# A change to a kernel

A Trainium2 kernel in raw Bass. Each change is traced through the code before it is run; then its result is given, and at the end why.

## The inputs

From the reference program:

~~~python
kernel_name = 'mk_gnn_ffn_d2_gnn_r16_7f3113'
~~~

The reference program's inputs, by name, type and shape:

~~~text
x: float32 [6250, 256]
src: int32 [106250]
dst: int32 [106250]
edge_attr_64: float32 [106250, 64]
L0_gnn_Wq: float32 [256, 256]
L0_gnn_bq: float32 [256]
L0_gnn_Wk: float32 [256, 256]
L0_gnn_bk: float32 [256]
L0_gnn_Wv: float32 [256, 256]
L0_gnn_bv: float32 [256]
L0_gnn_Wskip: float32 [256, 256]
L0_gnn_bskip: float32 [256]
L0_gnn_Wgate: float32 [1, 768]
L0_gnn_bgate: float32 [1]
L0_gnn_ln_w: float32 [256]
L0_gnn_ln_b: float32 [256]
L0_gnn_prelu_a: float32 []
L0_ffn_W_gat: float32 [256, 16]
L0_ffn_att_src: float32 [4, 4]
L0_ffn_att_dst: float32 [4, 4]
L0_ffn_b_gat: float32 [16]
L0_ffn_ln_gamma: float32 [16]
L0_ffn_ln_beta: float32 [16]
L0_ffn_W1: float32 [4, 256, 512]
L0_ffn_b1: float32 [4, 512]
L0_ffn_W2: float32 [4, 512, 256]
L0_ffn_b2: float32 [4, 256]
L0_ffn_edge_index: int32 [2, 65536]
L1_gnn_W: float32 [256, 256]
L1_gnn_W_e: float32 [64, 256]
L1_gnn_att_src: float32 [8, 32]
L1_gnn_att_dst: float32 [8, 32]
L1_gnn_att_edge: float32 [8, 32]
L1_gnn_bias: float32 [256]
L1_gnn_gamma: float32 [256]
L1_gnn_beta: float32 [256]
L1_ffn_Wr: float32 [256, 8]
L1_ffn_br: float32 [8]
L1_ffn_W1: float32 [8, 256, 256]
L1_ffn_b1: float32 [8, 256]
L1_ffn_g1: float32 [8, 256]
L1_ffn_be1: float32 [8, 256]
L1_ffn_m1: float32 [8, 256]
L1_ffn_v1: float32 [8, 256]
L1_ffn_W2: float32 [8, 256, 256]
L1_ffn_b2: float32 [8, 256]
L1_ffn_g2: float32 [8, 256]
L1_ffn_be2: float32 [8, 256]
L1_ffn_m2: float32 [8, 256]
L1_ffn_v2: float32 [8, 256]
L1_ffn_Wo: float32 [8, 256, 256]
L1_ffn_bo: float32 [8, 256]
~~~

## The kernel

This version passes the check below. Parts that the changes do not touch are left out, as marked.

~~~python
from contextlib import ExitStack
import numpy as np
import concourse.bass as bass
from concourse import mybir
F32 = mybir.dt.float32
BF16 = mybir.dt.bfloat16
I32 = mybir.dt.int32
ALU = mybir.AluOpType
ACT = mybir.ActivationFunctionType
AX = mybir.AxisListType.X
P = 128
N = 6250
D = 256
NODE_TILES = -(-N // P)
# ... lines 15 to 17 left out
ROWS = TPC * P
# ... lines 19 to 24 left out
U = 4
# ... lines 26 to 31 left out
        self.pairs = -(-self.edge_tiles // 2)
        self.tiles = 2 * self.pairs
# ... lines 34 to 40 left out
GRAPH = EdgeList("g", 106250)
HOP = EdgeList("f", HOPS + NP)
R = 16
ROUNDS = GRAPH.steps // R
RS = R // 2
assert ROUNDS * R == GRAPH.steps and ROUNDS == 58 and GRAPH.stops == GRAPH.real_stops
MASK = P + (P + 1) + P + P
EARLY = P + (P + 1)
class Tally:
    def __init__(self, eng, sem):
        self.eng, self.sem = eng, sem
        self.before, self.per, self.turn, self.here = 0, 0, 0, 0
    def loop(self, turn, per):
        self.before += self.here
        self.turn, self.per, self.here = turn, per, 0
# ... lines 56 to 58 left out
        self.turn, self.per, self.here = 0, 0, 0
# ... lines 60 to 68 left out
        for sem in self.sems:
            self.nc.gpsimd.sem_clear(sem)
            self.nc.release_semaphore(sem)
    def sb(self, name, shape, dt=F32):
        return self.ctx.enter_context(self.nc.sbuf_tensor(f"{self.name}_{name}", shape, dt))
# ... lines 74 to 77 left out
    def sem(self, name):
        self.sems.append(self.nc.alloc_semaphore(f"{self.name}_{name}"))
        return self.sems[-1]
# ... lines 81 to 109 left out
            dve.tensor_scalar(K["minus_col"][:, :], K["pcol"][:, :], -1.0, None, ALU.mult)
# ... lines 111 to 126 left out
def stage_sort(nc, T, K, places):
# ... lines 128 to 130 left out
    NT = NODE_TILES
# ... lines 132 to 158 left out
        loaded = s.sem("loaded")
# ... lines 160 to 311 left out
        self.early = 16 * 16
        self.pair = held("pair", [P, HOP_TILES, 2])
class Scatter:
    B = 8
    def __init__(self, s, places, first, last, loops=False, placed=None):
        self.places, self.loops, self.placed = places, loops, placed
        self.first, self.turns = first, (last - first) // (2 * self.B)
        assert self.turns * 2 * self.B == last - first
        self.pos = s.sb("scatter_pos", [P, 2, self.B], I32)
        self.pair = s.sb("scatter_pair", [P, 2, self.B, 2], I32)
        self.staged = s.sem("scatter_staged")
        self.put = [s.gather_sem("put0"), s.gather_sem("put1")]
    def pool(self, pool, T):
        of, B = self.places, self.B
        loops = NODE_TILES if self.loops else 0
        for c in range(loops):
            pool.indirect_dma_start(out=T["f_pairs"], out_offset=bass.IndirectOffsetOnAxis(ap=of.loop_pos[:, c:c + 1], axis=0),
                                    in_=of.loop_pair[:, c, :], in_offset=None).then_inc(self.put[0], 16)
        with pool.Fori(0, self.turns) as i:
            for h in range(2):
                at = self.first + (2 * i + h) * B
# ... lines 333 to 336 left out
                pool.tensor_copy(self.pos[:, h, :], of.pos[:, bass.ds(at, B)]).then_inc(self.staged, 1)
                pool.wait_ge(self.staged, 2 * i + h + 1)
                pool.nop(nofuse=True)
                for u in range(B):
                    pool.indirect_dma_start(out=T["f_pairs"],
                                            out_offset=bass.IndirectOffsetOnAxis(ap=self.pos[:, h, u:u + 1], axis=0),
                                            in_=self.pair[:, h, u, :], in_offset=None).then_inc(self.put[h], 16)
        for h in range(2):
            pool.wait_ge(self.put[h], 16 * (B * self.turns + loops * (1 - h)))
def stage_split(nc, T, K):
    n = HOP.edge_tiles
    with ExitStack() as ctx:
        s = Scope(nc, ctx, "p")
        pairs = s.sb("pairs", [P, n, 2], I32)
        ends = s.sb("ends", [P, 2, n], I32)
        loaded = s.sem("loaded")
# ... lines 353 to 356 left out
        def _(sp):
            sp.dma_start(pairs[:, :, :], T["f_pairs"].rearrange("(p n) c -> p n c", p=P)).then_inc(loaded, 16)
# ... lines 359 to 363 left out
        def _(dve):
            dve.wait_ge(loaded, 16)
            for k in range(2):
                dve.tensor_copy(ends[:, k, :], pairs[:, :, k]).then_inc(split, 1)
def stage_schedule(nc, T, K, L):
    B, W = L.blocks, L.blocks * P
    with ExitStack() as ctx:
        s = Scope(nc, ctx, "m" + L.name)
        last_i = s.sb("last_i", [P, L.pair_blocks], I32)
        last = s.sb("last", [P, L.pair_blocks])
# ... lines 374 to 387 left out
        i_row = s.sb("i_row", [1, W])
        j_row = s.sb("j_row", [1, W // 2])
# ... lines 390 to 399 left out
        loaded = s.sem("loaded")
# ... lines 401 to 428 left out
        def _(sp):
            sp.wait_ge(filled, 1)
            with nc.allow_non_contiguous_dma(reason="one destination of each pair of tiles"):
                sp.dma_start(last_i[:, 0:full // P], pair_rows[0:full, 2 * P - 1:2 * P].rearrange("(b p) a -> p (b a)", p=P)
                             ).then_inc(loaded, 16)
                sp.dma_start(last_i[0:rest, full // P:full // P + 1], pair_rows[full:L.pairs, 2 * P - 1:2 * P]).then_inc(loaded, 16)
# ... lines 435 to 437 left out
            sp.dma_start(T[L.name + "_i_row"].rearrange("(a s) -> a s", a=1), i_row_i[:, :]).then_inc(stored, 16)
            sp.dma_start(T[L.name + "_j_row"].rearrange("(a s) -> a s", a=1), j_row_i[:, :]).then_inc(stored, 16)
# ... lines 440 to 491 left out
        def _(pe):
# ... lines 493 to 503 left out
            for k in range(2):
                for b in range(B):
                    of = val[:, 0, b, :] if k == 0 else rel[:, b, :]
# ... lines 507 to 510 left out
class Norm:
    def __init__(self, s, turn=True):
# ... lines 513 to 546 left out
    def scalar(self, act, K, c):
        act.wait_ge(self.var_ready, c + 1)
        act.activation(self.sd[:, :], self.mv[:, :, 1], ACT.Sqrt, bias=K["eps"][:, 0:1]).then_inc(self.sd_ready, 1)
# ... lines 550 to 563 left out
def stage_l0_project(nc, T, K, places):
    with ExitStack() as ctx:
# ... lines 566 to 569 left out
        bias = s.sb("bias", [P, 4 * D])
        out = s.sb("out", [P, 2 * TPC, 4 * D])
        pq = s.ps("pq", [P, 2, 2 * 512])
        loaded = s.sem("loaded")
# ... lines 574 to 582 left out
        def _(sp):
            sp.sem_inc(stored, 64)
            n.load(sp, T["x0"], 0)
            for k, m in enumerate(names):
                sp.dma_start(w[:, k, :, :], T["L0_gnn_W" + m].rearrange("(a p) f -> p a f", p=P)).then_inc(loaded, 16)
                sp.dma_start(bias[:, k * D:(k + 1) * D], bcast_rows(T["L0_gnn_b" + m], P)).then_inc(loaded, 16)
# ... lines 589 to 604 left out
        def _(dve):
# ... lines 606 to 610 left out
            def add_bias(c, tiles):
                for t in tiles:
                    dve.wait_ge(projected, TPC * c + t + 1)
                    to = out[:, bass.ds(c % 2 * TPC + t, 1), :].rearrange("p a w -> p (a w)")
                    dve.tensor_tensor(to, pq[:, t % 2, :], bias[:, :], ALU.add).then_inc(biased, 1)
# ... lines 616 to 657 left out
def stage_dot(nc, T, K, L, score):
    H = 4
    STOPS = DEPTH * U // 2
    with ExitStack() as ctx:
# ... lines 662 to 664 left out
        i_row = s.sb("i_row", [1, L.stops], I32)
        spread = s.sb("spread", [P, DEPTH, U * P])
# ... lines 667 to 672 left out
        loaded = s.sem("loaded")
        spread_in = [s.sem(f"spread_in{h}") for h in range(DEPTH)]
# ... lines 675 to 682 left out
        rel_flat = T[L.name + "_rel_rows"].rearrange("s e -> (s e)")
        @block.sync
        def _(sp):
            sp.dma_start(src[:, :], T[L.name + "_src_t"]).then_inc(loaded, 16)
            sp.dma_start(i_row[:, :], T[L.name + "_i_row"][0:L.stops].rearrange("(a s) -> a s", a=1)).then_inc(loaded, 16)
            sp.dma_start(keys[:, :, :], rows_of(T["l0_k"])).then_inc(loaded, 16)
            with sp.Fori(0, L.turns) as i:
                for h in range(DEPTH):
                    g = i * DEPTH + h
                    sp.wait_ge(apart_ready, g + 1)
                    sp.dma_start(spread[:, h, :], rel_flat[bass.ds(g * U * P, U * P)].partition_broadcast(P)
                                 ).then_inc(spread_in[h], 16)
# ... lines 695 to 707 left out
        def _(act):
            act.sem_inc(apart_ready, DEPTH)
            act.sem_inc(hot_ready, DEPTH)
            with act.Fori(0, L.turns) as i:
                for h in range(DEPTH):
                    g = i * DEPTH + h
                    act.wait_ge(spread_in[h], 16 * (i + 1))
                    act.activation(apart[:, h, :], spread[:, h, :], ACT.Abs, bias=K["minus_col"][:, 0:1]).then_inc(apart_ready, 1)
                    act.wait_ge(apart_ready, DEPTH + g + 1)
                    act.wait_ge(keys_out, g + 1)
                    act.activation(hot[:, h, :], apart[:, h, :], ACT.Relu, scale=-1.0, bias=K["ones"][:, 0:1]).then_inc(hot_ready, 1)
# ... lines 719 to 749 left out
def stage_softmax(nc, T, K, L, H, scale, score, places=None):
    B, S = L.blocks, L.steps
    W = B * P
    with ExitStack() as ctx:
# ... lines 754 to 775 left out
        loaded = s.sem("loaded")
# ... lines 777 to 794 left out
        def _(sp):
            for to, of in ((key, "_key_rows"), (rel, "_rel_rows")):
                sp.dma_start(to[:, :, :], T[L.name + of].rearrange("(b s) e -> s b e", s=P)).then_inc(loaded, 16)
# ... lines 798 to 904 left out
        def _(pe):
# ... lines 906 to 924 left out
            for b in range(B):
                for k in range(2):
                    at = (b * 2 + k) * H
# ... lines 928 to 937 left out
def stage_sum(nc, T, K, L, H, W, weight, acc, table):
# ... lines 939 to 942 left out
    with ExitStack() as ctx:
        s = Scope(nc, ctx, "a" + L.name + str(H))
        rel = s.sb("rel", [P, L.steps])
        i_row = s.sb("i_row", [1, L.stops], I32)
# ... lines 947 to 950 left out
        loaded = s.sem("loaded")
# ... lines 952 to 965 left out
        def _(sp):
            sp.dma_start(src[:, :], T[L.name + "_src_t"]).then_inc(loaded, 16)
            sp.dma_start(i_row[:, :], T[L.name + "_i_row"][0:L.stops].rearrange("(a s) -> a s", a=1)).then_inc(loaded, 16)
# ... lines 969 to 998 left out
        def _(dve):
            def weigh(i, h):
                g = i * DEPTH + h
                dve.wait_ge(got_in[h], 16 * U * (i + 1))
                dve.tensor_copy(idx[:, h, :], src[:, bass.ds((g + DEPTH) % (LAST + 1) * U, U)]).then_inc(idx_ready, 1)
                dve.wait_ge(summed, g + 1)
                w = weight[:, bass.ds(g * U, U), :]
                dve.tensor_copy(rhs[:, h, :, W:W + H], w)
                dve.tensor_tensor(rhs[:, h, :, 0:W].rearrange("p u (h c) -> p u h c", h=H),
                                  got[:, h, :, :].rearrange("p u (h c) -> p u h c", h=H),
                                  w.unsqueeze(3).broadcast_to((P, U, H, C)), ALU.mult).then_inc(rhs_ready, 1)
            def tiles_of(i):
                return nc.values_load_multi_w_load_instructions(i_row[0:1, bass.ds(i * STOPS, STOPS)],
                                                                engines=[mybir.EngineType.DVE],
                                                                min_val=0, max_val=NODE_TILES - 1)[1]
# ... lines 1014 to 1056 left out
def over_tiles(ap, tiles=TPC):
# ... lines 1058 to 1063 left out
class EdgeScores:
    L, H, A = GRAPH, 8, 64
    TILES = 8
# ... lines 1067 to 1069 left out
    FULL = GRAPH.edges // (TILES * P)
    assert HALVES * TILES == GRAPH.tiles and FULL == HALVES - 1 and (CHUNKS - 1) * PER < HALVES <= CHUNKS * PER and PER % RING == 0
    def __init__(self, s):
        A, H = self.A, self.H
# ... lines 1074 to 1099 left out
        A, H = self.A, self.H
# ... lines 1101 to 1106 left out
    def load(self, act, T, n, slot):
        rows, to = T["edge_attr_64"], self.attr[:, slot, :, :]
# ... lines 1109 to 1112 left out
        at = self.FULL * self.TILES * P
        whole, odd = divmod(self.L.edges - at, P)
        act.dma_start(to[0:odd, whole, :], rows[at + whole * P:self.L.edges, :]).then_inc(self.odd_in, 16)
        act.wait_ge(self.odd_in, 16)
        act.dma_start(to[:, 0:whole, :], rows[at:at + whole * P, :].rearrange("(u p) a -> p u a", p=P)).then_inc(self.attr_in[slot], 16)
# ... lines 1118 to 1135 left out
    def score(self, pe, n, m):
        pe.wait_ge(self.attr_t_ready, 2 + n + 1)
        pe.wait_ge(self.edge_ready, n + 1)
        w = 2 * self.H
        for k in range(self.TILES // 2):
            mm = pe.matmul(self.p_edge[:, m % 2, k * w:(k + 1) * w], self.attr_t[:, m % 2, k, :], self.ve[:, :], start=True, stop=True)
        mm.then_inc(self.edge_out, 1)
def stage_l0_finish(nc, T, K, sums, places):
    H, W = 4, D
    E = EdgeScores
    with ExitStack() as ctx:
# ... lines 1147 to 1165 left out
        loaded = [s.sem("loaded0"), s.sem("loaded1")]
# ... lines 1167 to 1206 left out
        def _(dve):
# ... lines 1208 to 1212 left out
            def finish(c, h, turn):
                skip, x0, out = slot(skips, c), slot(x0s, c), slot(outs, c)
# ... lines 1215 to 1247 left out
        def _(act):
            def gates(c):
                act.wait_ge(z_ready, c + 1)
                act.activation(gate[:, :], z[:, :], ACT.Sigmoid, bias=g_bias[:, 0:1]).then_inc(gate_ready, 1)
# ... lines 1252 to 1281 left out
def stage_hop_project(nc, T, K):
    H, E = 4, 4
    W = H * E
    with ExitStack() as ctx:
# ... lines 1286 to 1289 left out
        row = s.sb("row", [P, TPC, W + H])
# ... lines 1291 to 1293 left out
        loaded = s.sem("loaded")
# ... lines 1295 to 1300 left out
        def _(sp):
# ... lines 1302 to 1305 left out
            with sp.Fori(0, CHUNKS) as c:
# ... lines 1307 to 1309 left out
                sp.dma_start(chunk_of(T["f_table"], c), row[:, :, :]).then_inc(stored, 16)
# ... lines 1311 to 1358 left out
def stage_masks(nc, T, K, L):
    B, W = L.blocks, L.blocks * P
    with ExitStack() as ctx:
# ... lines 1362 to 1366 left out
        mask = s.sb("mask", [P, B, MASK])
        ends = s.sb("ends", [ROUNDS, 1 + 2 * R])
        link = s.sb("link", [ROUNDS, 2 * R])
        loaded = s.sem("loaded")
# ... lines 1371 to 1377 left out
        def _(sp):
            for to, of in ((key, "_key_rows"), (rel, "_rel_rows")):
                sp.dma_start(to[:, :, :], T[L.name + of].rearrange("(b s) e -> s b e", s=P)).then_inc(loaded, 16)
            sp.wait_ge(filled, 1)
            with nc.allow_non_contiguous_dma(reason="the first and last destination of each step"):
                for k, at in enumerate((0, P - 1)):
                    sp.dma_start(ends[:, 1 + k:1 + 2 * R:2],
                                 key_rows[0:ROUNDS * R, at:at + 1].rearrange("(p r) a -> p (r a)", r=R)).then_inc(ends_in, 16)
                sp.dma_start(ends[1:ROUNDS, 0:1], key_rows[0:(ROUNDS - 1) * R, P - 1:P].rearrange("(p r) a -> p (r a)", r=R)[:, R - 1:R]
# ... lines 1387 to 1389 left out
            sp.dma_start(T[L.name + "_masks"].rearrange("(b s) e -> s b e", s=P), mask[:, :, :]).then_inc(stored, 16)
            sp.wait_ge(stored, 32)
        @block.vector
        def _(dve):
# ... lines 1394 to 1402 left out
            for k, at in enumerate((0, P - 1)):
                to = mask[:, :, EARLY + k * P:EARLY + (k + 1) * P]
                ins = dve.tensor_tensor(to, key[:, :, :], key[:, :, at:at + 1].broadcast_to((P, B, P)), ALU.not_equal)
            dlink.done(ins)
            dve.tensor_scalar(mask[:, :, P + 1:2 * P], mask[:, :, P + 1:2 * P], -BIG, None, ALU.mult)
            dve.tensor_scalar(mask[:, :, EARLY:MASK], mask[:, :, EARLY:MASK], -BIG, None, ALU.mult).then_inc(ready, 1)
# ... lines 1409 to 1411 left out
def stage_l1_edges(nc, T, K, acc):
    L, H, C = GRAPH, 8, 32
    V = C + 1
    WV = H * V
    ROW = WV + H
    NT = NODE_TILES
    B4 = R // U
    SUMS = 4
    assert 3 * RS % SUMS == 0
    with ExitStack() as ctx:
        s = Scope(nc, ctx, "w")
# ... lines 1423 to 1438 stand in the diff
        rel0 = s.sb("rel0", [H, ROUNDS])
        lane_i = s.sb("lane_i", [P, 2], I32)
        lane = s.sb("lane", [P, 2])
# ... lines 1442 to 1458 left out
        of = s.sb("of", [H, 2 * R + 2])
# ... lines 1460 to 1466 left out
        pd = s.ps("pd", [P, 512])
# ... lines 1468 to 1470 left out
        p_one, p_chain, p_tops = px[:, 0:P], px[0:H, P:P + 2 * R], px[:, 2 * P:2 * P + 2 * R]
        p_weight, p_fade = pwf[:, 0:P], pwf[:, P:P + H]
        loaded = s.sem("loaded")
# ... lines 1474 to 1480 stand in the diff
        got_in = [s.gather_sem(f"got_in{k}") for k in range(3)]
        idx_ready = s.sem("idx_ready")
        apart_ready = s.sem("apart_ready")
        spread_apart = s.sem("spread_apart")
        hot_t_ready = s.sem("hot_t_ready")
        expanded = s.sem("expanded")
        dst_taken = s.sem("dst_taken")
        based = s.sem("based")
        one_ready = s.sem("one_ready")
# ... lines 1490 to 1496 stand in the diff
        fade_ready = s.sem("fade_ready")
        fade_mat_ready = s.sem("fade_mat_ready")
        fade_out = s.sem("fade_out")
# ... lines 1500 to 1502 left out
        weights_out = s.sem("weights_out")
        rhs_ready = s.sem("rhs_ready")
        hot_ready = s.sem("hot_ready")
        summed = s.sem("summed")
        added = s.sem("added")
        block = ctx.enter_context(nc.Block())
# ... lines 1509 to 1539 stand in the diff
                sp.dma_start(rel0[:, :], T[L.name + "_rel_rows"][0:L.steps, 0:1].rearrange("(p r) a -> p (r a)", r=R)[:, 0]
# ... lines 1541 to 1561 stand in the diff
            pool.iota(cols_i[:, :], pattern=[[1, P]], base=0, channel_multiplier=0).then_inc(iotas, 1)
            def gather(p, k, free):
                pool.wait_ge(idx_ready, p + 1)
                for b in range(B4):
                    if free:
                        pool.wait_ge(summed, RS * (p - 3) + 2 * b + 2)
# ... lines 1568 to 1577 left out
            gather(ROUNDS - 1, (ROUNDS - 1) % 3, True)
        @block.scalar
        def _(act):
            def make_hot(p, k, b):
                n = p * B4 + b
                if not isinstance(p, int) or n >= 3:
                    act.wait_ge(summed, 2 * n - 4)
                act.activation(hot[:, (k * B4 + b) % 3, :, :], apart[:, k, b * U:(b + 1) * U, :], ACT.Relu, scale=-1.0,
                               bias=K["ones"][:, 0:1]).then_inc(hot_ready, 1)
            def make_apart(p, k, b):
# ... lines 1588 to 1610 stand in the diff
                hot_t_of(0)
                hot_of(-1, 1)
                hot_t_of(1)
                apart_of(0)
                hot_of(-1, 2)
                hot_t_of(2)
                if now_:
                    act.wait_ge(drop_ready, p + 1)
                    act.activation(fade[:, :], drop[:, :], ACT.Exp).then_inc(fade_ready, 1)
                apart_of(1)
                hot_t_of(3)
                hot_of(-1, 3)
                apart_of(2)
# ... lines 1624 to 1641 stand in the diff
            link.done(dve.memset(links[:, :, :], -BIG))
# ... lines 1643 to 1649 stand in the diff
            link.done(split_in_three(dve, link, to_dst[:, :, :], [parts[:, :, k, :] for k in range(3)]))
            dve.sem_inc(parts_ready, 1)
            dve.wait_ge(iotas, 2)
            dve.tensor_scalar(lane_i[:, 0:1], lane_i[:, 0:1], H.bit_length() - 1, None, ALU.arith_shift_right)
            dve.tensor_scalar(lane_i[:, 1:2], lane_i[:, 1:2], H - 1, None, ALU.bitwise_and)
            link.done(dve.tensor_scalar(cols_i[:, :], cols_i[:, :], H - 1, None, ALU.bitwise_and))
            dve.tensor_copy(cols[:, :], cols_i[:, :])
            link.done(dve.tensor_copy(lane[:, :], lane_i[:, :]))
# ... lines 1658 to 1665 stand in the diff
                if isinstance(p, int) and p == 0:
                    dve.wait_ge(edge_in, 16)
                for n in range(RS):
                    ins = dve.tensor_tensor(base[:, 2 * n:2 * n + 2, :], got[:, k, 2 * n:2 * n + 2, WV:ROW],
                                            edge[:, bass.ds(pair[n] * 2, 2), :], ALU.add)
                dve.wait_ge(expanded, B4 * (p + 1))
                dve.tensor_reduce(from_dst[:, :, :], pd[:, 0:R * 3 * H].rearrange("p (r k h) -> p r h k", k=3, h=H), AX, ALU.add
                                  ).then_inc(dst_taken, 1)
                dve.wait_ge(dst_taken, p + 1)
                dve.tensor_tensor(base[:, :, :], base[:, :, :], from_dst[:, :, :], ALU.add).then_inc(based, 1)
                dve.wait_ge(based, p + 1)
                flat = base[:, :, :].rearrange("p r h -> p (r h)")
                dve.scalar_tensor_tensor(one[:, :], flat, 0.2, flat, ALU.mult, ALU.max).then_inc(one_ready, 1)
            def spans(p):
                dve.wait_ge(early_in, 16 * (p + 1))
                dve.wait_ge(one_turned, p + 1)
                link.done(dve.tensor_tensor(now[:, :], p_one, early[:, 0:P], ALU.add))
                dve.tensor_tensor_scan(seg[:, :], early[:, P:2 * P], now[:, :], -BIG, ALU.add, ALU.max)
                link.done(dve.tensor_tensor_scan(bwd[:, ::-1], early[:, P + 1:2 * P + 1][:, ::-1], now[:, ::-1], -BIG, ALU.add, ALU.max))
                dve.tensor_scalar(ends[:, :, 0], diag[:, :], bwd[:, 0:1], None, ALU.mult)
                dve.tensor_scalar(ends[:, :, 1], diag[:, :], seg[:, P - 1:P], None, ALU.mult).then_inc(ends_ready, 1)
                dve.tensor_tensor(tops[:, :], seg[:, :], bwd[:, :], ALU.max).then_inc(early_free, 1)
            def chains(p):
                dve.tensor_copy(of[:, :], links[:, bass.ds(p, 1), :].rearrange("h a n -> h (a n)"))
                dve.wait_ge(chained, p + 1)
                link.done(dve.tensor_copy(chain[:, 1:2 * R + 1], p_chain))
                dve.tensor_tensor_scan(c_left[:, :], of[:, 0:2 * R + 1], chain[:, :], -BIG, ALU.add, ALU.max)
                link.done(dve.tensor_tensor_scan(c_right[:, ::-1], of[:, 1:2 * R + 2][:, ::-1], chain[:, ::-1], -BIG, ALU.add, ALU.max))
# ... lines 1694 to 1699 left out
            def differences(p):
# ... lines 1701 to 1704 left out
                link.done(dve.tensor_tensor(picked[:, :, :], p_tops.rearrange("p (r k) -> p r k", k=2),
                                            diag[:, :].unsqueeze(2).broadcast_to((P, R, 2)), ALU.mult))
                link.done(dve.tensor_reduce(mine[:, :], picked[:, :, :].rearrange("p r k -> p k r"), AX, ALU.add))
                dve.wait_ge(late_in, 16 * (p + 1))
# ... lines 1709 to 1715 stand in the diff
                w = p_weight[:, b * U * H:(b + 1) * U * H].rearrange("p (u h) -> p u h", h=H)
                dve.tensor_tensor(rows, rows, w.unsqueeze(3).broadcast_to((P, U, H, V)), ALU.mult).then_inc(rhs_ready, 1)
            def add(p, k, n, tile):
                g = p * RS + n
                dve.wait_ge(summed, g + 1)
                dve.wait_ge(added, p * (RS + 1) + n + 1)
                to = acc[:, bass.ds(tile, 1), :].rearrange("p a w -> p (a w)")
# ... lines 1723 to 1746 stand in the diff
                    weigh(p - 1, one_back, 1)
                    add(p - 1, one_back, 0, tile[2])
                    add(p - 1, one_back, 1, tile[3])
                if now_:
                    chains(p)
                if behind:
# ... lines 1753 to 1766 stand in the diff
            round_(1, 1, 0, True, True, False)
            done = link.here
            round_(2, 2, 0, True, True, True)
            done = link.here - done
            with dve.Fori(0, 17) as i:
                link.loop(i, 3 * done)
                for k in range(3):
                    round_(3 * i + 3 + k, k, i + 1, True, True, True)
            link.leave(17)
            for p in range(54, ROUNDS):
                round_(p, p % 3, p // 3, True, True, True)
            round_(ROUNDS, ROUNDS % 3, 0, False, True, True)
            round_(ROUNDS + 1, (ROUNDS + 1) % 3, 0, False, False, True)
        @block.tensor
        def _(pe):
            pe.wait_ge(parts_ready, 1)
            def expand(p, b, tile):
                pe.wait_ge(hot_t_ready, p * B4 + b + 1)
                if b == 0 and not (isinstance(p, int) and p == 0):
# ... lines 1786 to 1792 stand in the diff
                pe.wait_ge(rhs_ready, p * B4 + b + 1)
                pe.wait_ge(hot_ready, p * B4 + b + 1)
                for n in range(2 * b, 2 * b + 2):
                    if not isinstance(p, int) or p * RS + n >= SUMS:
                        pe.wait_ge(added, p * (RS + 1) + n - SUMS + 2 + (n - SUMS) // RS)
                    for u in range(2 * n, 2 * n + 2):
                        mm = pe.matmul(pa[:, (k * RS + n) % SUMS, 0:WV], hot[:, (k * B4 + b) % 3, u - b * U, :], got[:, k, u, 0:WV],
                                       start=(u == 2 * n), stop=(u == 2 * n + 1))
                    mm.then_inc(summed, 1)
            def hop(p, b):
# ... lines 1803 to 1811 left out
                else:
                    pe.wait_ge(fade_mat_ready, p + 1)
                    if not isinstance(p, int) or p:
                        pe.wait_ge(rhs_ready, B4 * p)
                    pe.matmul(p_fade, first_hot[:, :], fade_mat[:, :], start=True, stop=True).then_inc(fade_out, 1)
                    pe.wait_ge(exp_ready, p + 1)
# ... lines 1818 to 1824 stand in the diff
                def hop_of(n):
                    if now_:
                        hop(p, n)
                def expand_of(b):
                    if ahead:
                        expand(p + 1, b, tile)
                hop_of(0)
                sums_of(0)
                expand_of(0)
                hop_of(1)
                sums_of(1)
                expand_of(1)
                hop_of(2)
                sums_of(2)
                expand_of(2)
                expand_of(3)
                sums_of(3)
                hop_of(3)
            round_(-1, 2, True, False, False)
            round_(0, 0, True, True, False)
            round_(1, 1, True, True, True)
            with pe.Fori(0, 18) as i:
                for k in range(3):
                    round_(3 * i + 2 + k, (2 + k) % 3, True, True, True)
            round_(56, 2, True, True, True)
            round_(57, 0, False, True, True)
            round_(58, 1, False, False, True)
def stage_hop_sum(nc, T, K, weight, rows, acc):
    L, H, W = HOP, 4, 16
# ... lines 1854 to 1857 left out
    with ExitStack() as ctx:
# ... lines 1859 to 1862 left out
        i_row = s.sb("i_row", [1, L.stops], I32)
# ... lines 1864 to 1867 left out
        loaded = s.sem("loaded")
# ... lines 1869 to 1876 left out
        def _(sp):
            sp.dma_start(rel[:, :], T[L.name + "_rel_t"]).then_inc(loaded, 16)
            sp.dma_start(i_row[:, :], T[L.name + "_i_row"][0:L.stops].rearrange("(a s) -> a s", a=1)).then_inc(loaded, 16)
        @block.scalar
        def _(act):
            act.wait_ge(rel_ready, 1)
            with act.Fori(0, L.turns) as i:
                for h in range(1, DEPTH, 2):
# ... lines 1885 to 1887 left out
                    for u in range(U):
                        act.activation(apart[:, b, u, :], K["frow"][:, :], ACT.Abs, bias=minus_rel[:, bass.ds(g * U + u, 1)]
                                       ).then_inc(apart_ready, 1)
                    act.wait_ge(apart_ready, U * (i * DEPTH // 2 + b + 1))
                    act.activation(hot[:, h, :, :], apart[:, b, :, :], ACT.Relu, scale=-1.0, bias=K["ones"][:, 0:1]
                                   ).then_inc(hot_ready[1], 1)
        @block.vector
        def _(dve):
# ... lines 1896 to 1900 left out
            link.done(dve.tensor_tensor(rows[:, :, :].rearrange("p s (h c) -> p s h c", h=H),
                                        rows[:, :, :].rearrange("p s (h c) -> p s h c", h=H),
                                        weight[:, :, :].unsqueeze(3).broadcast_to((P, L.steps, H, C)), ALU.mult))
# ... lines 1904 to 1913 left out
            with dve.Fori(0, L.turns) as i:
                _, tile = nc.values_load_multi_w_load_instructions(i_row[0:1, bass.ds(i * STOPS, STOPS)],
                                                                   engines=[mybir.EngineType.DVE], min_val=0, max_val=NODE_TILES - 1)
# ... lines 1917 to 1942 left out
def stage_hop_gate(nc, T, K, acc):
    H, E, NT = 4, 4, NODE_TILES
    W = H * E
    with ExitStack() as ctx:
# ... lines 1947 to 1958 left out
        at = s.sb("at", [P, NT, E])
        first = s.sb("first", [P, NT])
# ... lines 1961 to 1964 left out
        loaded = s.sem("loaded")
# ... lines 1966 to 2032 left out
def stage_hop_scores_and_experts(nc, T, K, score, kept):
    L, H, W, KEEP = HOP, 4, 20, 16
    E, F = 4, 2 * D
    FC = F // P
# ... lines 2037 to 2047 left out
    with ExitStack() as ctx:
# ... lines 2049 to 2052 left out
        spread = s.sb("spread", [P, DEPTH, U * P])
# ... lines 2054 to 2057 left out
        i_row = s.sb("i_row", [1, L.stops], I32)
# ... lines 2059 to 2070 left out
        pd = s.ps("pd", [P, 2, 512])
        loaded = s.sem("loaded")
        spread_in = [s.sem(f"spread_in{h}") for h in range(DEPTH)]
# ... lines 2074 to 2092 left out
        rel_flat = T[L.name + "_rel_rows"].rearrange("s e -> (s e)")
        @block.sync
        def _(sp):
# ... lines 2096 to 2098 left out
            sp.dma_start(i_row[:, :], T[L.name + "_i_row"][0:L.stops].rearrange("(a s) -> a s", a=1)).then_inc(loaded, 16)
# ... lines 2100 to 2104 left out
            with sp.Fori(0, CHUNKS) as c:
                for k in range(SLOTS):
                    g, h = c * SLOTS + k, k % DEPTH
                    sp.wait_ge(hot_ready, g + 1)
                    sp.dma_start(spread[:, h, :], rel_flat[bass.ds(g * U * P, U * P)].partition_broadcast(P)
                                 ).then_inc(spread_in[h], 16)
# ... lines 2111 to 2135 left out
        def _(act):
# ... lines 2137 to 2151 left out
            with act.Fori(0, CHUNKS) as c:
                for k in range(SLOTS):
                    g, h = c * SLOTS + k, k % DEPTH
                    act.wait_ge(spread_in[h], 16 * (c * (SLOTS // DEPTH) + k // DEPTH + 1))
                    act.activation(spread[:, h, :], spread[:, h, :], ACT.Abs, bias=K["minus_col"][:, 0:1]).then_inc(apart_ready, 1)
                    act.wait_ge(apart_ready, DEPTH + g + 1)
                    act.wait_ge(dst_out, g + 1)
                    act.activation(hot[:, h, :], spread[:, h, :], ACT.Relu, scale=-1.0, bias=K["ones"][:, 0:1]).then_inc(hot_ready, 1)
                    if k == SLOTS // 2:
                        n.scalar(act, K, c + 1)
                    for kind, e, f in pieces[k]:
                        if kind == "up":
                            act.wait_ge(up, (c * E + e) * FC + f + 1)
                            act.activation(hid[:, e % 2, f, :].rearrange("p (h r) -> p h r", h=2), ph[:, f % 2, :, 0:HALF], ACT.Gelu,
                                           bias=b1[:, e * FC + f:e * FC + f + 1]).then_inc(hid_ready, 1)
# ... lines 2167 to 2210 left out
        def _(pe):
# ... lines 2212 to 2223 left out
            with pe.Fori(0, CHUNKS) as c:
                pe.wait_ge(xt_ready, c + 1)
                for k in range(SLOTS):
                    g, h = c * SLOTS + k, k % DEPTH
                    if h == 0:
                        _, tile = nc.values_load_multi_w_load_instructions(
                            i_row[0:1, bass.ds((c * (SLOTS // DEPTH) + k // DEPTH) * STOPS, STOPS)],
                            engines=[mybir.EngineType.PE], min_val=0, max_val=NODE_TILES - 1)
# ... lines 2232 to 2256 left out
def stage_l1_project(nc, T, K):
    H, E = 8, 4
    V = D // H + 1
    WV = H * V
    with ExitStack() as ctx:
# ... lines 2262 to 2269 left out
        row = s.sb("row", [P, TPC, WV + H])
# ... lines 2271 to 2274 left out
        loaded = s.sem("loaded")
# ... lines 2276 to 2293 left out
        def _(sp):
# ... lines 2295 to 2305 left out
            def back(c):
                sp.wait_ge(src_ready, c + 1)
                sp.dma_start(chunk_of(T["l1_table"], c), row[:, :, :]).then_inc(row_stored, 16)
# ... lines 2309 to 2329 left out
        def _(dve):
# ... lines 2331 to 2346 left out
            def back(c):
# ... lines 2348 to 2352 left out
                dve.tensor_reduce(row[:, :, WV:WV + H], by_head(t1[:, :, :]), AX, ALU.add).then_inc(src_ready, 1)
# ... lines 2354 to 2400 left out
def stage_l1_finish(nc, T, K, sums):
    H, W = 8, D
    V = W // H + 1
    with ExitStack() as ctx:
# ... lines 2405 to 2408 left out
        bias = s.sb("bias", [P, D])
# ... lines 2410 to 2416 left out
        loaded = [s.sem("loaded0"), s.sem("loaded1")]
# ... lines 2418 to 2471 left out
def stage_experts3(nc, T, K):
    E = 8
    BN_EPS = 0.001
    with ExitStack() as ctx:
# ... lines 2476 to 2499 left out
        loaded = s.sem("loaded")
# ... lines 2501 to 2526 left out
        def _(sp):
# ... lines 2528 to 2546 left out
            at = (CHUNKS - 1) * ROWS
            full = (N - at) // P
            acc = acc_of(CHUNKS - 1)
            sp.dma_start(T["out"][at:at + full * P, :].rearrange("(t p) f -> p t f", p=P), acc[:, 0:full, :]).then_inc(stored, 16)
            at += full * P
            sp.dma_start(T["out"][at:N, :], acc[0:N - at, full, :]).then_inc(stored, 16)
# ... lines 2553 to 2622 left out
        def _(act):
            act.wait_ge(var_ready, 1)
            act.activation(sdv[:, :, :], par[:, :, 4, :], ACT.Sqrt, bias=bn_eps[:, 0:1]).then_inc(bn_sd, 1)
# ... lines 2626 to 2637 left out
            def chunk(c, more):
                for k, (layer, e) in enumerate(order):
                    to = (h1, h2)[layer]
                    for f in range(2):
                        act.wait_ge(up, c * PER + 2 * k + f + 1)
                        act.activation(to[:, e % 2, f, :].rearrange("p (h r) -> p h r", h=2), ph[:, f, :, 0:HALF], ACT.Relu,
                                       scale=bn[:, layer, 0, 2 * e + f:2 * e + f + 1],
                                       bias=bn[:, layer, 1, 2 * e + f:2 * e + f + 1]).then_inc(act_done, 1)
# ... lines 2646 to 2657 left out
        def _(pe):
# ... lines 2659 to 2671 left out
            def layer(c, which, e):
# ... lines 2673 to 2675 left out
                of = (xt[:, :, :], h1[:, e % 2, :, :])[which]
# ... lines 2677 to 2683 left out
            def last(c, e):
# ... lines 2685 to 2721 left out
    for L in (GRAPH, HOP):
# ... lines 2723 to 2744 left out
        T[name] = nc.dram_tensor("tmp_" + name, shape, dt).ap()
    with ExitStack() as ctx:
        K = {name: ctx.enter_context(nc.sbuf_tensor("const_" + name, shape, F32)) for name, shape in
             (("frow", [P, P]), ("pcol", [P, 1]), ("minus_col", [P, 1]), ("ident", [P, P]), ("below", [P, P]), ("ones", [P, P]), ("eps", [P, 1]))}
# ... lines 2749 to 2790 left out
~~~

## The check

Each version is built for the chip and then run in the instruction-level simulator with its race detector on. The run must end, and the outputs must be finite and agree with the reference within bounds. A version can fail by a data race, a semaphore race, a deadlock, NaN or inf, wrong values, a read of memory that it has not written, or a refusal by the build. The simulator fills memory that was never written with NaN and refuses most reads of bytes that still belong to an earlier tile.

## Change 1, to the kernel above

~~~diff
--- before.py
+++ after.py
@@ -1423,16 +1423,16 @@
         src = s.sb("src", [P, L.steps], I32)
         rel = s.sb("rel", [P, L.steps])
         i_row = s.sb("i_row", [1, L.stops], I32)
-        j_row = s.sb("j_row", [1, L.stops], I32)
+        ij_row = s.sb("ij_row", [1, ROUNDS + 2, 2 * RS], I32)
         idx = s.sb("idx", [P, 3, R], I32)
         got = s.sb("got", [P, 3, R, ROW])
         edge = s.sb("edge", [P, L.tiles, H])
-        spread = s.sb("spread", [P, 3, U * P])
+        spread = s.sb("spread", [P, B4, U * P])
         to_dst = s.sb("to_dst", [P, NT, H])
         parts = s.sb("parts", [P, NT, 3, H], BF16)
         apart = s.sb("apart", [P, 3, R, P], BF16)
         hot = s.sb("hot", [P, 3, U, P])
-        hot_t = s.sb("hot_t", [P, 2, U * P], BF16)
+        hot_t = s.sb("hot_t", [P, B4, U * P], BF16)
         early = s.sb("early", [P, EARLY])
         late = s.sb("late", [P, 2 * P])
         links = s.sb("links", [H, ROUNDS, 2 * R + 2])
@@ -1474,7 +1474,7 @@
         iotas = s.sem("iotas")
         set_up = s.sem("set_up")
         parts_ready = s.sem("parts_ready")
-        spread_in = [s.sem(f"spread_in{k}") for k in range(3)]
+        spread_in = [s.sem(f"spread_in{b}") for b in range(B4)]
         early_in = s.sem("early_in")
         late_in = s.sem("late_in")
         edge_in = s.sem("edge_in")
@@ -1490,7 +1490,6 @@
         one_turned = s.sem("one_turned")
         ends_ready = s.sem("ends_ready")
         early_free = s.sem("early_free")
-        late_free = s.sem("late_free")
         chained = s.sem("chained")
         tops_ready = s.sem("tops_ready")
         drop_ready = s.sem("drop_ready")
@@ -1509,31 +1508,33 @@
         rel_flat = T[L.name + "_rel_rows"].rearrange("s e -> (s e)")
         WHY = "the numbers of tiles are clamped where they are made"
         DVE, PE = mybir.EngineType.DVE, mybir.EngineType.PE
-        def values(row, at, n, engine):
-            return nc.values_load_multi_w_load_instructions(row[0:1, bass.ds(at, n)], engines=[engine], min_val=0,
-                                                            max_val=(NT if row is i_row else L.pairs) - 1,
+        def values(of, engine):
+            return nc.values_load_multi_w_load_instructions(of, engines=[engine], min_val=0, max_val=L.pairs - 1,
                                                             skip_runtime_bounds_check_because=WHY)[1]
+        def tiles(found):
+            return [nc.s_assert_within(x, 0, NT - 1, skip_runtime_bounds_check_because=WHY) for x in found]
+        def mask_rows(p, a, b):
+            return T[L.name + "_masks"][bass.ds(p * R, R), a:b].unsqueeze(1).broadcast_to((R, H, b - a))
+        def load_masks(dma, p):
+            dma.dma_start(early[:, :], mask_rows(p, 0, EARLY)).then_inc(early_in, 16)
+            dma.dma_start(late[:, :], mask_rows(p, EARLY, MASK)).then_inc(late_in, 16)
         @block.sync
         def _(sp):
-            def spread_rel(p, k, b):
-                m = p * B4 + b
-                if not isinstance(p, int) or m >= 3:
-                    sp.wait_ge(hot_t_ready, m - 2)
-                sp.dma_start(spread[:, (k * B4 + b) % 3, :], rel_flat[bass.ds(m * (U * P), U * P)].partition_broadcast(P)
-                             ).then_inc(spread_in[(k * B4 + b) % 3], 16)
-            def mask_rows(p, a, b):
-                return T[L.name + "_masks"][bass.ds(p * R, R), a:b].unsqueeze(1).broadcast_to((R, H, b - a))
-            def early_masks(p):
-                sp.dma_start(early[:, :], mask_rows(p, 0, EARLY)).then_inc(early_in, 16)
-            def late_masks(p):
-                sp.dma_start(late[:, :], mask_rows(p, EARLY, MASK)).then_inc(late_in, 16)
-            spread_rel(0, 0, 0)
-            spread_rel(0, 0, 1)
-            spread_rel(0, 0, 2)
+            def spread_rel(p):
+                for b in range(B4):
+                    if not isinstance(p, int):
+                        sp.wait_ge(hot_t_ready, (p - 1) * B4 + b + 1)
+                    sp.dma_start(spread[:, b, :], rel_flat[bass.ds((p * B4 + b) * (U * P), U * P)].partition_broadcast(P)
+                                 ).then_inc(spread_in[b], 16)
             sp.dma_start(src[:, :], T[L.name + "_src_t"]).then_inc(loaded, 16)
             sp.dma_start(rel[:, :], T[L.name + "_rel_t"]).then_inc(loaded, 16)
-            for row, name in ((i_row, "_i_row"), (j_row, "_j_row")):
-                sp.dma_start(row[:, :], T[L.name + name][0:L.stops].rearrange("(a s) -> a s", a=1)).then_inc(loaded, 16)
+            sp.dma_start(i_row[:, :], T[L.name + "_i_row"][0:L.stops].rearrange("(a s) -> a s", a=1)).then_inc(loaded, 16)
+            first = RS - 2
+            sp.dma_start(ij_row[:, 1, 2:RS], T[L.name + "_i_row"][0:first].rearrange("(a s) -> a s", a=1)).then_inc(loaded, 16)
+            sp.dma_start(ij_row[:, 2:ROUNDS + 2, 0:RS],
+                         T[L.name + "_i_row"][first:first + ROUNDS * RS].rearrange("(a p s) -> a p s", a=1, s=RS)).then_inc(loaded, 16)
+            sp.dma_start(ij_row[:, 0:ROUNDS, RS:2 * RS],
+                         T[L.name + "_j_row"][0:L.stops].rearrange("(a p s) -> a p s", a=1, s=RS)).then_inc(loaded, 16)
             sp.dma_start(to_dst[:, :, :], T["l1_adst"]).then_inc(loaded, 16)
             sp.dma_start(edge[:, :, :], T[L.name + "_edge"]).then_inc(edge_in, 16)
             with nc.allow_non_contiguous_dma(reason="one value of each round"):
@@ -1541,21 +1542,9 @@
                              .partition_broadcast(H)).then_inc(loaded, 16)
             sp.wait_ge(set_up, 1)
             sp.dma_start(links[:, :, 1:1 + 2 * R], T[L.name + "_links"].partition_broadcast(H)).then_inc(loaded, 16)
-            early_masks(0)
-            late_masks(0)
-            spread_rel(0, 0, 3)
-            def round_(p, k):
-                for b in range(2):
-                    spread_rel(p + 1, (k + 1) % 3, b)
-                sp.wait_ge(early_free, p + 1)
-                early_masks(p + 1)
-                for b in range(2, B4):
-                    spread_rel(p + 1, (k + 1) % 3, b)
-                sp.wait_ge(late_free, p + 1)
-                late_masks(p + 1)
-            with sp.Fori(0, ROUNDS // 3) as i:
-                for k in range(3):
-                    round_(3 * i + k, k)
+            spread_rel(0)
+            with sp.Fori(1, ROUNDS) as p:
+                spread_rel(p)
         @block.gpsimd
         def _(pool):
             pool.iota(lane_i[:, :], pattern=[[0, 2]], base=0, channel_multiplier=1).then_inc(iotas, 1)
@@ -1588,23 +1577,22 @@
                 for u in range(b * U, (b + 1) * U):
                     ins = act.activation(apart[:, k, u, :], K["frow"][:, :], ACT.Abs, bias=rel[:, bass.ds(p * R + u, 1)])
                 ins.then_inc(apart_ready, 1)
-            def make_hot_t(p, k, b, turn):
+            def make_hot_t(p, b):
                 m = p * B4 + b
-                n = k * B4 + b
-                act.wait_ge(spread_in[n % 3], 16 * (B4 * turn + n // 3 + 1))
-                act.activation(spread[:, n % 3, :], spread[:, n % 3, :], ACT.Abs, bias=K["minus_col"][:, 0:1]).then_inc(spread_apart, 1)
+                act.wait_ge(spread_in[b], 16 * (p + 1))
+                act.activation(spread[:, b, :], spread[:, b, :], ACT.Abs, bias=K["minus_col"][:, 0:1]).then_inc(spread_apart, 1)
                 act.wait_ge(spread_apart, m + 1)
-                if not isinstance(p, int) or m >= 2:
-                    act.wait_ge(expanded, m - 1)
-                act.activation(hot_t[:, b % 2, :], spread[:, n % 3, :], ACT.Relu, scale=-1.0,
+                if not isinstance(p, int) or p:
+                    act.wait_ge(expanded, m - B4 + 1)
+                act.activation(hot_t[:, b, :], spread[:, b, :], ACT.Relu, scale=-1.0,
                                bias=K["ones"][:, 0:1]).then_inc(hot_t_ready, 1)
-            def round_(p, k, turn, ahead, now_, behind):
+            def round_(p, k, ahead, now_, behind):
                 def hot_of(q, b):
                     if (behind if q == -1 else now_):
                         make_hot(p + q, (k + q) % 3, b)
                 def hot_t_of(b):
                     if ahead:
-                        make_hot_t(p + 1, (k + 1) % 3, b, turn + (k + 1) // 3)
+                        make_hot_t(p + 1, b)
                 def apart_of(b):
                     if ahead:
                         make_apart(p + 1, (k + 1) % 3, b)
@@ -1624,18 +1612,21 @@
                 if now_:
                     act.wait_ge(diff_ready, p + 1)
                     act.activation(exps[:, :], now[:, :], ACT.Exp).then_inc(exp_ready, 1)
+                    if ahead:
+                        load_masks(act, p + 1)
                 hot_of(0, 0)
                 apart_of(3)
+            load_masks(act, 0)
             act.wait_ge(set_up, 2)
-            round_(-1, 2, -1, True, False, False)
-            round_(0, 0, 0, True, True, False)
-            round_(1, 1, 0, True, True, True)
+            round_(-1, 2, True, False, False)
+            round_(0, 0, True, True, False)
+            round_(1, 1, True, True, True)
             with act.Fori(0, 18) as i:
                 for k in range(3):
-                    round_(3 * i + 2 + k, (2 + k) % 3, i + (2 + k) // 3, True, True, True)
-            round_(56, 2, 18, True, True, True)
-            round_(57, 0, 19, False, True, True)
-            round_(58, 1, 19, False, False, True)
+                    round_(3 * i + 2 + k, (2 + k) % 3, True, True, True)
+            round_(56, 2, True, True, True)
+            round_(57, 0, False, True, True)
+            round_(58, 1, False, False, True)
         @block.vector
         def _(dve):
             link = Tally(dve, s.sem("dve"))
@@ -1643,7 +1634,7 @@
             dve.sem_inc(set_up, 1)
             dve.memset(acc[:, :, :], 0.0)
             link.done(dve.memset(chain[:, 0:1], -BIG))
-            dve.wait_ge(loaded, 7 * 16)
+            dve.wait_ge(loaded, 9 * 16)
             link.done(dve.tensor_scalar(rel[:, :], rel[:, :], -1.0, None, ALU.mult))
             dve.sem_inc(set_up, 1)
             dve.tensor_copy(idx[:, :, :], src[:, 0:3 * R].rearrange("p (k r) -> p k r", r=R)).then_inc(idx_ready, 3)
@@ -1658,8 +1649,7 @@
             dve.tensor_scalar(diag[:, :], K["frow"][:, 0:R], lane[:, 0:1], None, ALU.is_equal)
             dve.tensor_scalar(of_head[:, :], K["frow"][:, 0:H], lane[:, 1:2], None, ALU.is_equal)
             link.done(dve.tensor_scalar(to_head[:, :], cols[:, :], K["pcol"][0:H, 0:1], None, ALU.is_equal))
-            def score(p, k, turn):
-                pair = values(j_row, p * RS, RS, DVE)
+            def score(p, k, turn, pair):
                 dve.wait_ge(got_in[k], 16 * R * (turn + 1))
                 if not isinstance(p, int) or p + 3 < ROUNDS:
                     dve.tensor_copy(idx[:, k, :], src[:, bass.ds((p + 3) % ROUNDS * R, R)]).then_inc(idx_ready, 1)
@@ -1709,7 +1699,6 @@
                 dve.wait_ge(early_free, p + 1)
                 for k in range(2):
                     link.done(dve.scalar_tensor_tensor(tops[:, :], late[:, k * P:(k + 1) * P], mine[:, k:k + 1], tops[:, :], ALU.add, ALU.max))
-                dve.sem_inc(late_free, 1)
                 dve.tensor_tensor(now[:, :], now[:, :], tops[:, :], ALU.subtract).then_inc(diff_ready, 1)
             def weigh(p, k, b):
                 rows = got[:, k, b * U:(b + 1) * U, 0:WV].rearrange("p u (h v) -> p u h v", h=H)
@@ -1723,24 +1712,26 @@
                 dve.tensor_tensor(to, to, pa[:, (k * RS + n) % SUMS, 0:WV], ALU.add).then_inc(added, 1)
             def fade_first(p, tile):
                 dve.wait_ge(fade_out, p + 1)
-                dve.wait_ge(weights_out, p + 1)
                 if not isinstance(p, int) or p:
                     dve.wait_ge(added, p * (RS + 1))
                 to = acc[:, bass.ds(tile, 1), :].rearrange("p a (h v) -> p (a h) v", h=H)
                 dve.scalar_tensor_tensor(to, p_fade.unsqueeze(2).broadcast_to((P, H, V)), 1.0, to, ALU.add, ALU.mult).then_inc(added, 1)
             def round_(p, k, turn, now_, behind, late_adds):
                 one_back, two_back = (k - 1) % 3, (k - 2) % 3
+                n = 2 * RS if now_ else RS if behind else 2
+                skip = 0 if late_adds else 2
+                found = [None] * skip + list(values(ij_row[0:1, bass.ds(p, 1), skip:n].rearrange("a p s -> a (p s)"), DVE))
+                tile = [None] * skip + tiles(found[skip:min(n, RS)])
                 if now_:
-                    score(p, k, turn)
-                first = 0 if late_adds else 2
-                last = RS if behind else 2
-                tile = [None] * first + list(values(i_row, (p - 1) * RS - 2 + first, last - first, DVE))
+                    score(p, k, turn, found[RS:n])
+                if behind:
+                    dve.wait_ge(weights_out, p)
+                    weigh(p - 1, one_back, 0)
                 if late_adds:
                     add(p - 2, two_back, RS - 2, tile[0])
                     add(p - 2, two_back, RS - 1, tile[1])
                 if behind:
                     fade_first(p - 1, tile[2])
-                    weigh(p - 1, one_back, 0)
                 if now_:
                     spans(p)
                 if behind:
@@ -1753,14 +1744,13 @@
                     weigh(p - 1, one_back, 2)
                     add(p - 1, one_back, 2, tile[4])
                     add(p - 1, one_back, 3, tile[5])
-                if behind:
                     weigh(p - 1, one_back, 3)
                 if now_:
                     differences(p)
                 if behind:
                     add(p - 1, one_back, 4, tile[6])
                     add(p - 1, one_back, 5, tile[7])
-            score(0, 0, 0)
+            score(0, 0, 0, values(ij_row[0:1, 0, RS:2 * RS], DVE))
             spans(0)
             chains(0)
             differences(0)
@@ -1786,7 +1776,7 @@
                     pe.wait_ge(dst_taken, p)
                 for u in range(U):
                     r = b * U + u
-                    mm = pe.matmul(pd[:, r * 3 * H:(r + 1) * 3 * H], hot_t[:, b % 2, u * P:(u + 1) * P],
+                    mm = pe.matmul(pd[:, r * 3 * H:(r + 1) * 3 * H], hot_t[:, b, u * P:(u + 1) * P],
                                    parts[:, bass.ds(tile[r // 2], 1), :, :].rearrange("p a k h -> p (a k h)"), start=True, stop=True)
                 mm.then_inc(expanded, 1)
             def sums(p, k, b):
@@ -1818,7 +1808,7 @@
                     pe.transpose(p_weight, exps[:, :], K["ident"][:, :]).then_inc(weights_out, 1)
             def round_(p, k, ahead, now_, behind):
                 if ahead:
-                    tile = values(i_row, (p + 1) * RS, RS, PE)
+                    tile = tiles(values(i_row[0:1, bass.ds((p + 1) * RS, RS)], PE))
                 def sums_of(b):
                     if behind:
                         sums(p - 1, (k - 1) % 3, b)
~~~

### Trace

1. The diff, hunk by hunk.
- Buffers: `j_row` becomes `ij_row` [1, 60, 16]; `spread` goes from 3 to B4 = 4 slots, `hot_t` from 2 to 4.
- `spread_in` has 4 semaphores; `late_free` is removed.
- `values` takes an access pattern, `tiles` narrows the range, `load_masks` is new. SP loads three pieces of `ij_row` and runs `spread_rel` in `Fori(1, ROUNDS)`; its mask loads and their waits go.
- `make_hot_t` indexes by `b`, with new waits on `spread_in[b]` and `expanded`.
- ACT issues `load_masks(act, 0)` at its head and `load_masks(act, p + 1)` after the Exp.
- DVE waits `loaded` for 9*16; `score` takes `pair`; the `late_free` increment goes; the `weights_out` wait and `weigh(.., 0)` move ahead of the late adds.
- PE reads `hot_t[:, b]` and loads tiles from `i_row`.

2. Space. `ij_row` is 960*4 = 3840 B, `spread` gains 2048 B, `hot_t` gains 2*512*2 = 2048 B, `j_row` goes. The other tiles are partly left out and growth is a few KiB, so no total is formed.

3. `loaded`. Increments: `src`, `rel`, `i_row`, three `ij_row`, `to_dst`, `rel0`, `links` = 9, matching `9 * 16`. `links` needs `set_up` >= 1, which DVE gives before this wait. ACT's `wait_ge(set_up, 2)` follows it. No cycle.

4. Who writes `ij_row`, with RS = 8? Columns 0:8 are written for row 1 at 2:8 (`i_row[0:6]`) and rows 2..59 (`i_row[6:470]`). Columns 8:16 are written for rows 0..57. The three destinations are disjoint. Reads: `score(0,..)` takes row 0, 8:16. Round 1 has skip 2, n 16: row 1, 2:16. Rounds 2..57 read whole rows. Round 58 has n = 8, round 59 n = 2, both inside the written left half. Row p column s holds `i_row[6 + (p-2)*8 + s]` = `(p-1)*8 - 2 + s`, the old index. The source end 470 exceeds what the old code read (57*8+8 = 464 at most, round 59: 462, 463). The scratch row is stored whole from `i_row_i`, of width blocks*64; steps = 928 is not a multiple of 128, so the width is plausibly 512, but its declared shape is left out.

5. `spread` ring. SP, p=1, b=0: waits `hot_t_ready` >= 1, given by the Relu that last read `spread[:, 0]` for p=0. p=57, b=3: waits 56*4+4 = 228, the Relu of p=56, b=3. ACT calls `make_hot_t` for p = 0..57 (round -1 to 56) and waits `spread_in[b]` >= 16(p+1); SP gives 58 loads per slot, one in flight per semaphore. All are consumed, so none outlives the block. `spread_rel(0)` now sits after `wait_ge(set_up, 1)`, which DVE meets at once.

6. `hot_t`. Writing slot b for p=1, b=0 (m=4) waits `expanded` >= 1, the expand of p=0, b=0 that read it. m=231 waits 228, expand of p=56, b=3. PE waits `hot_t_ready` >= p*4+b+1 before reading. The wait is looser than before, which cannot add a cycle.

7. Mask reload on ACT. Removed: `sp.wait_ge(early_free, p + 1)` and `sp.wait_ge(late_free, p + 1)`. Now `act.wait_ge(diff_ready, p + 1)` precedes the Exp and then the DMAs. Is every reader of `early` and `late` for round p done? In `differences(p)`, `dve.wait_ge(early_free, p + 1)` follows the last `early` readers (the scans are closed by `link.done`, and `early_free` comes after), both `late` readers are wrapped in `link.done`, and the subtract that increments `diff_ready` comes last. The wait precedes the DMA on ACT's queue, so the overwrite is ordered by that semaphore. The DMA need not wait for the Exp: it touches `now` and `exps` only. Semaphores: the increments of `early_in` from 16(p+1) upward come after DVE's wait at 16(p+1), by the same chain. ACT loads p=0 at the head and p+1 = 1..57 in rounds 0..56; round 57 has `ahead` false. 58 loads meet 58 waits. The head load reads `g_masks` from an earlier stage's block. `spans(p+1)` waits on a load issued after `diff_ready` p+1, which DVE gave a round earlier.

8. Reordered `weigh(p-1, one_back, 0)`. It now waits `weights_out` >= p, the same count `fade_first(p-1)` used, so the read of `p_weight` stays behind the transpose. `fade_first` follows in DVE order and keeps `fade_out`. Deadlock? The transpose of hop(p-1, 3) ends PE round p-1, after `sums(p-2, 3)`, which for n=6,7 waits `added` >= 9(p-2)+4 and +5, the adds n=2,3 of p-2, done in DVE round p-1. It never needed the late adds n=6,7.

9. PSUM: `p_weight = pwf[:, 0:P]` and `p_fade = pwf[:, P:P + H]` share one tensor, 136 columns, one bank. The Trainium skill, PSUM — Partial Sum Buffer, says two engines on one bank and quadrant collide even at different columns. Writers: in hop(p,3) the matmul into `p_fade` waits `fade_mat_ready` >= p+1 and `rhs_ready` >= 4p; the transpose follows after `exp_ready` >= p+1. Readers in DVE round p: `weigh(p-1, 0)`, `fade_first(p-1)`, `weigh(p-1, 1..3)`. All stand after `weights_out` >= p, so after both writes of hop(p-1). The next write, hop(p,3), waits `rhs_ready` >= 4p, given by `weigh(p-1, 3)`. Is the read of `p_fade` in `fade_first(p-1)` finished by then? It precedes `weigh(p-1, 1)`, and `add(p-1, .., 0)` waits `added` >= 9(p-1)+1, the increment of `fade_first` itself, before `weigh(p-1, 2)` and `weigh(p-1, 3)`. That wait orders it.

10. `added` sequence. Per round: add 6, add 7 of p-2, fade, adds 0..5, unchanged in order. p=2: late adds wait 7 and 8, raise it to 9; `fade_first(1)` waits 9. Does the earlier `weigh` clash on `got`? It writes `got[:, one_back, 0:4, 0:WV]`, loaded and awaited in `score(p-1)`; the late adds touch `acc` and `pa` only. `rhs_ready` now fires before the late adds, so `sums(p-1, 0)` could start earlier: n=0 writes `pa` slot (k*8)%4 = 0 and waits `added` >= 9(p-1) - 2 - 1 = 9(p-2)+6, the add n=4 (slot 0); n=1 waits +7, add n=5 (slot 1). Late adds read slots 2 and 3. Whether a slot is a full bank: WV = 264 columns; the declaration of `pa` is left out. The old code already let `sums` n=2,3 overlap adds on slots 0,1 with per-slot waits only, which needs a bank per slot.

11. Registers. DVE now holds up to 16 loaded values at once, where 8 pairs and then 8 tiles were loaded in turn, three times per loop body. The Trainium skill does not say how many registers an engine has or how many one load may fill. ACT gains dynamic-offset DMAs, legal as HWDGE copies without cast. This remains open.

12. Weighing. No step found a certain fault. The riskiest new access is the ACT-issued overwrite of `early` and `late`, closed by `act.wait_ge(diff_ready, p + 1)` together with `dve.wait_ge(early_free, p + 1)` and the `link.done` waits. Residual risks are a build refusal over registers (step 11), the read up to index 470 (step 4), and the race detector's view of a DMA behind an engine wait. The version is expected to pass.

Verdict before the run: it passes the check (chance of passing: 64 in 100).

### Result

The version passed the check. It also gave the right result on a Trainium2 chip.

## Why change 1 passed

A near version read memory that it had not written, or went out of bounds:

~~~text
RuntimeError: Attempt to read data for sbuf tensor w_ij_row (id: 289) accessed memory that's potentially conflicting with
  - y_y (line 73, 
~~~

From that version to this one:

~~~diff
--- before.py
+++ after.py
@@ -1720,6 +1720,7 @@
                 one_back, two_back = (k - 1) % 3, (k - 2) % 3
                 n = 2 * RS if now_ else RS if behind else 2
-                found = values(ij_row[0:1, bass.ds(p, 1), 0:n].rearrange("a p s -> a (p s)"), DVE)
-                tile = tiles(found[0:min(n, RS)])
+                skip = 0 if late_adds else 2
+                found = [None] * skip + list(values(ij_row[0:1, bass.ds(p, 1), skip:n].rearrange("a p s -> a (p s)"), DVE))
+                tile = [None] * skip + tiles(found[skip:min(n, RS)])
                 if now_:
                     score(p, k, turn, found[RS:n])
~~~

The most fragile new access is the register load from `ij_row`. SP fills it in three pieces: `ij_row[:, 1, 2:RS]`, `ij_row[:, 2:ROUNDS + 2, 0:RS]` and `ij_row[:, 0:ROUNDS, RS:2 * RS]`. With RS = 8, nothing writes row 0 columns 0:8, row 1 columns 0:2, or rows 58 and 59 columns 8:16.

`skip = 0 if late_adds else 2` keeps the loads off row 1's hole: `round_(1, 1, 0, True, True, False)` has no late adds and loads columns 2:16. Row 0 is read only at `RS:2 * RS`, and `n` limits rounds 58 and 59 to 8 and 2 columns.

The near version loaded `0:n`, so round 1 took row 1 columns 0 and 1. Its message names `w_ij_row` and an earlier tensor `y_y`; it gives no index, but these two words are the only reads that the differing lines add. The rule is the check's: most reads of bytes still belonging to an earlier tile are refused, this register load among them, used or not. No add of round 1 uses the two values; no chip run of the near version is shown.

The reload of `early` and `late` from ACT holds through `act.wait_ge(diff_ready, p + 1)`, whose increment follows `dve.wait_ge(early_free, p + 1)` and the `link.done` waits on both readers of `late`.

The trace in hindsight. Step 4 decided it: "Round 1 has skip 2, n 16: row 1, 2:16" matches the loads to the writers; step 12 ranked the mask reload as riskier. Step 4's "464 at most" beside "462, 463" mixes an end with indices: the old highest index was 463, the new one 469. Guesses on left-out lines: the `_i_row` width in step 4, a bank per `pa` slot in step 10, the meaning of `link.done` in step 7, one bank for `pwf` and the `else` branch of `hop` as b = 3 in steps 8 and 9, the space in step 2. The passing build and run settle the registers of step 11, the source end 470, the space, and the detector's view of the ACT loads.

To carry over. When index rows are merged into one SBUF table filled by several partial DMAs, list the unwritten cells and test every load's range against them in the first and last rounds, including values that are loaded but never used.
